# A change to a kernel

A Trainium2 kernel in raw Bass. Each change is traced through the code before it is run; then its result is given, and at the end why.

## The kernel

This version passes the check below. Parts that the changes do not touch are left out, as marked.

~~~python
from contextlib import ExitStack
import concourse.bass as bass
from concourse import mybir
F32 = mybir.dt.float32
F32R = mybir.dt.float32r
F16 = mybir.dt.float16
BF16 = mybir.dt.bfloat16
ALU = mybir.AluOpType
ACT = mybir.ActivationFunctionType
AX = mybir.AxisListType
P = 128
MASKED = -3.0e38
LN_EPS = 1e-5
LN_B_EPS = 1e-3
TINY = 1e-30
UNIT_ROWS = [(0, 1), (2,), (3,)]
NU = len(UNIT_ROWS)
SCORE_AT = {0: 0, 1: 256, 2: 0, 3: 0}
SCORE_N = {0: 256, 1: 256, 2: 384, 3: 512}
def unit_blocks(u):
    return [(i, j) for i in UNIT_ROWS[u] for j in range(i + 1)]
def hybrid_kernel(nc, x_in, a_wq, a_wk, a_wv, a_wo, b_wq, b_wk, b_wv, b_wo, gamma, beta,
                  f_win, f_bin, f_w1, f_b1, f_w2, f_b2, f_wout, f_bout, out):
    B, S, D = x_in.shape
    H, _, E = b_wq.shape
    O = a_wq.shape[0]
    M, INNER = f_w1.shape
    QB = S // P
    NT = B * QB
    OC = O // P
    HP = H // 2
    PAIRS = B * HP
    J = INNER // 2
    SLOTS = 2 * HP
    assert D == P and S == 4 * P and 2 * E == P and 2 * M == P and H * E == O
    with ExitStack() as ctx:
        def sb(name, shape, dt=F32):
            return ctx.enter_context(nc.sbuf_tensor(name, shape, dt))
        sems = {}
        def sem(name):
            if name not in sems:
                sems[name] = ctx.enter_context(nc.semaphore(name))
            return sems[name]
        def wait(eng, name, count):
            if isinstance(count, int) and count <= 0:
                return
            eng.wait_ge(sem(name), count)
        bank = [ctx.enter_context(nc.psum_tensor(f"bank{i}", [P, 512], F32)) for i in range(8)]
        ident = sb("ident", [P, P])
# ... lines 50 to 80 left out
        yt = sb("yt", [P, B * S])
        xt_hi = sb("xt_hi", [P, B * S], F32R)
        xt_lo = sb("xt_lo", [P, B * S], F32R)
        prob = [sb(f"prob{u}", [P, 512]) for u in range(NU)]
        prob_t_hi = [sb(f"prob_t_hi{u}", [P, 512], F16) for u in range(NU)]
        prob_t_lo = [sb(f"prob_t_lo{u}", [P, 512], F16) for u in range(NU)]
        def split_product(pe, dst, lhs_hi, lhs_lo, rhs_hi, rhs_lo, start=True, stop=True):
            pe.matmul(dst, lhs_hi, rhs_hi, start=start, stop=False)
            pe.matmul(dst, lhs_hi, rhs_lo, start=False, stop=False)
            return pe.matmul(dst, lhs_lo, rhs_hi, start=False, stop=stop)
        def scores(pe, dst, u, g_hi, g_lo, x_hi, x_lo, at):
            for i in UNIT_ROWS[u]:
                c, n = SCORE_AT[i], SCORE_N[i]
                split_product(pe, dst[:, c:c + n], g_hi[:, i * P:(i + 1) * P], g_lo[:, i * P:(i + 1) * P],
                              x_hi[:, bass.ds(at, n)], x_lo[:, bass.ds(at, n)], stop=False)
                last = pe.matmul(dst[:, c + i * P:c + (i + 1) * P], ident_bf[:, :], mask_bf[:, :],
                                 start=False, stop=True)
            return last
        def row_maxima(dve, src, u, neg_max):
            for i in UNIT_ROWS[u]:
                c = SCORE_AT[i]
                last = dve.tensor_reduce(neg_max[:, i:i + 1], src[:, c:c + (i + 1) * P], AX.X, ALU.max,
                                         negate=True)
            return last
        def exponentials(act, src, u, neg_max, sums):
            at = 0
            for i in UNIT_ROWS[u]:
                c, n = SCORE_AT[i], (i + 1) * P
                last = act.activation(prob[u][:, at:at + n], src[:, c:c + n], ACT.Exp,
                                      bias=neg_max[:, i:i + 1], accum_out=sums[:, i:i + 1])
                at += n
            return last
        def transposes(pe, dst, src, n):
            for k in range(n):
                last = pe.transpose(dst[:, k * P:(k + 1) * P], src[:, k * P:(k + 1) * P], ident[:, :])
            return last
        def weighted_values(pe, dst, u, v_hi, v_lo):
            k = 0
            for i, j in unit_blocks(u):
                blk = slice(k * P, (k + 1) * P)
                pe.matmul(dst(i), prob_t_hi[u][:, blk], v_hi(j), start=(j == 0), stop=False)
                pe.matmul(dst(i), prob_t_hi[u][:, blk], v_lo(j), start=False, stop=False)
                last = pe.matmul(dst(i), prob_t_lo[u][:, blk], v_hi(j), start=False, stop=(j == i))
                k += 1
            return last
        def prepare_loads_scalar(act):
            for dst, src in a_loads:
                act.dma_start(dst, src).then_inc(sem(LOADED_A), 16)
        def prepare_loads_sync(sp):
            for dst, src in b_loads:
                sp.dma_start(dst, src).then_inc(sem(LOADED_B), 16)
            sp.wait_ge(sem("b2_zeroed"), 1)
            for dst, src in f_loads:
                sp.dma_start(dst, src).then_inc(sem(LOADED_F), 16)
# ... lines 135 to 180 left out
        def prepare_scalar(act):
            act.wait_ge(sem("qk_a_ps"), 1)
            act.activation(qk_a[:, :], bank[0][:, 0:P], ACT.Copy, scale=float(O) ** -0.5).then_inc(sem("qk_a"), 1)
            act.wait_ge(sem("qk_a"), 1)
            act.copy(qk_a_hi[:, :], qk_a[:, :]).then_inc(sem("qk_a_hi"), 1)
            for k in range(2):
                act.wait_ge(sem("wqk_b_t_ps"), k + 1)
                act.copy(wq_b_t[:, 4 * k:4 * k + 4, :], bank[3 + k][:, :]).then_inc(sem("wq_b_t"), 1)
            act.wait_ge(sem(LOADED_F), ALL_F)
            act.copy(win_hi[:, :], win2[:, :, :]).then_inc(sem("win_hi"), 1)
            for k in range(4):
                act.wait_ge(sem("qk_b_ps"), k + 1)
# ... lines 193 to 195 left out
                act.wait_ge(sem("qk_b"), k + 1)
                act.copy(qk_b_parts[:, hs, 0, :], qk_b[:, hs, :]).then_inc(sem("qk_b_hi"), 1)
            act.wait_ge(sem("wv_b_scaled"), 1)
            act.copy(wv_b_hi[:, :], wv_b[:, :, :]).then_inc(sem("wv_b_hi"), 1)
            act.wait_ge(sem("wo_b_scaled"), 1)
            act.copy(wo_b_parts[:, :, 0, :], wo_b[:, :, :]).then_inc(sem("wo_b_hi"), 1)
        def prepare_vector(dve):
            dve.wait_ge(sem("qk_a_hi"), 1)
# ... lines 204 to 217 left out
            dve.tensor_tensor(win_lo[:, :], win2[:, :, :].rearrange("p a m -> p (a m)"), win_hi[:, :].bitcast(F32),
                              ALU.subtract).then_inc(sem("win_lo"), 1)
            dve.wait_ge(sem("largest_all"), 1)
            dve.tensor_scalar_max(scale_up[:, :], largest_all[:, :], TINY).then_inc(sem("scale_up"), 1)
# ... lines 222 to 230 left out
            for k in range(4):
                dve.wait_ge(sem("qk_b_hi"), k + 1)
                hs = slice(k // 2 * 8 + k % 2, k // 2 * 8 + 8, 2)
                dve.tensor_tensor(qk_b_parts[:, hs, 1, :], qk_b[:, hs, :], qk_b_parts[:, hs, 0, :].bitcast(F32),
                                  ALU.subtract).then_inc(sem("qk_b_lo"), 1)
            dve.wait_ge(sem("wv_b_hi"), 1)
            dve.tensor_tensor(wv_b_lo[:, :], wv_b[:, :, :].rearrange("p h e -> p (h e)"), wv_b_hi[:, :].bitcast(F32),
                              ALU.subtract).then_inc(sem("wv_b_lo"), 1)
            dve.wait_ge(sem("wo_b_hi"), 1)
            dve.tensor_tensor(wo_b_parts[:, :, 1, :], wo_b[:, :, :], wo_b_parts[:, :, 0, :].bitcast(F32),
                              ALU.subtract).then_inc(sem("wo_b_lo"), 1)
        class Norm:
            def __init__(self, name, eps):
                self.name, self.eps = name, eps
                self.stats = sb(f"{name}_stats", [P, QB, 6])
                self.mean_var = sb(f"{name}_mean_var", [P, QB, 2])
                self.neg_mean = sb(f"{name}_neg_mean", [P, QB])
                self.var_eps = sb(f"{name}_var_eps", [P, QB])
                self.rstd = sb(f"{name}_rstd", [P, QB])
                self.y = sb(f"{name}_y", [P, QB, P])
                self.settle = sb(f"{name}_settle", [P, 2])
            def tokens(self):
                return self.y[:, :, :].rearrange("p a d -> p (a d)")
        def norm_statistics(dve, norm, src, n):
            for i in range(QB):
                last = dve.bn_stats(norm.stats[:, i, :], src(i))
            last.then_inc(sem(f"{norm.name}_st"), 1)
            wait(dve, f"{norm.name}_y", n)
            wait(dve, f"{norm.name}_st", n + 1)
            dve.memset(norm.settle[:, 0:1], 0.0)
            for i in range(QB):
                last = dve.bn_aggr(norm.mean_var[:, i, :], norm.stats[:, i, :])
            last.then_inc(sem(f"{norm.name}_mv"), 1)
        def norm_apply(pool, norm, src, n, free=()):
            name = norm.name
            wait(pool, f"{name}_mv", n + 1)
            pool.tensor_tensor(norm.neg_mean[:, :], norm.mean_var[:, :, 0], minus_one[:, :], ALU.mult)\
                .then_inc(sem(f"{name}_small"), 1)
            pool.tensor_tensor(norm.var_eps[:, :], norm.mean_var[:, :, 1], norm.eps[:, :], ALU.add)\
                .then_inc(sem(f"{name}_small"), 1)
            wait(pool, f"{name}_small", 3 * n + 2)
            pool.tensor_tensor(norm.rstd[:, :], norm.var_eps[:, :], rs_power[:, :], ALU.pow)\
                .then_inc(sem(f"{name}_small"), 1)
            for s, c in free:
                wait(pool, s, c)
            wait(pool, f"{name}_small", 3 * n + 3)
            pool.tensor_tensor(norm.settle[:, 1:2], minus_one[:, 0:1], minus_one[:, 0:1], ALU.mult)
            for i in range(QB):
                last = pool.tensor_scalar(norm.y[:, i, :], src(i), norm.neg_mean[:, i:i + 1], norm.rstd[:, i:i + 1],
                                          ALU.add, ALU.mult)
            last.then_inc(sem(f"{name}_y"), 1)
        ffn_norm = Norm("fn", ln_eps)
# ... lines 283 to 287 left out
        x_next = sb("x_next", [P, QB, P])
        x_attn = sb("x_attn", [P, QB, P])
        x_ffn = sb("x_ffn", [P, QB, P])
        x_done = sb("x_done", [P, QB, P])
        def seq(b):
            return bass.ds(b * QB, QB)
        def ffn_project_pe(pe, bk, n, before=()):
            wait(pe, f"fn_y", n + 1)
            for s, c in before:
                wait(pe, s, c)
            transposes(pe, bk, ffn_norm.tokens(), QB)\
                .then_inc(sem("f_xt_ps"), 1)
        def ffn_s_pe(pe, bk, n):
            wait(pe, "f_xt_lo", n + 1)
            split_product(pe, bk[:, :], win_hi[:, :], win_lo[:, :], ffn_x_hi[:, :], ffn_x_lo[:, :])\
                .then_inc(sem("f_s_ps"), 1)
        def ffn_out_pe(pe, bk, n):
            wait(pe, "f_add", J * n + J)
            for i in range(QB):
                last = pe.matmul(bk[:, i * P:(i + 1) * P], ffn_g[:, i * P:(i + 1) * P], wout2[:, :],
                                 start=True, stop=True)
            last.then_inc(sem("f_o_ps"), 1)
        def ffn_xhi_act(act, bk, n):
            wait(act, "f_xt_ps", n + 1)
            wait(act, "f_s_ps", n)
            act.copy(ffn_x_hi[:, :], bk[:, :]).then_inc(sem("f_xt_hi"), 1)
        def ffn_xlo_dve(dve, bk, n):
            wait(dve, "f_xt_hi", n + 1)
            dve.tensor_tensor(ffn_x_lo[:, :], bk[:, :], ffn_x_hi[:, :].bitcast(F32), ALU.subtract)\
                .then_inc(sem("f_xt_lo"), 1)
        def ffn_s_act(act, bk, n):
            wait(act, "f_s_ps", n + 1)
            wait(act, "f_relu", J * n)
            act.activation(ffn_s[:, :], bk[:, :], ACT.Identity, bias=bin_2[:, 0:1]).then_inc(sem("f_s"), 1)
        def ffn_relu_act(act, n, j):
            if j == 0:
                wait(act, "f_s", n + 1)
            wait(act, "f_add", J * n + max(j - RELUS + 1, 0))
            act.activation(ffn_relu[:, j % RELUS, :], ffn_s[:, :], ACT.Relu, bias=b1_2[:, j:j + 1],
                           scale=w1_2[:, j:j + 1]).then_inc(sem("f_relu"), 1)
        def ffn_add_dve(dve, n, j):
            wait(dve, "f_relu", J * n + j + 1)
            if j == 0:
                wait(dve, "f_o_ps", n)
                dve.tensor_scalar(ffn_g[:, :], ffn_relu[:, 0, :], w2_2[:, 0:1], b2_2[:, 0:1], ALU.mult, ALU.add)\
                    .then_inc(sem("f_add"), 1)
            else:
                wait(dve, "f_add", J * n + j)
                dve.scalar_tensor_tensor(out=ffn_g[:, :], in0=ffn_relu[:, j % RELUS, :], scalar=w2_2[:, j:j + 1],
                                         in1=ffn_g[:, :], op0=ALU.mult, op1=ALU.add)\
                    .then_inc(sem("f_add"), 1)
        def ffn_xb_pool(pool, n, x_written):
            wait(pool, "f_x2", n)
            wait(pool, *x_written)
            pool.tensor_tensor(ffn_xb[:, :, :], x_ffn[:, :, :], bout_sb[:, :].unsqueeze(1).broadcast_to([P, QB, P]), ALU.add)\
                .then_inc(sem("f_xb"), 1)
        def ffn_x_dve(dve, bk, n, free=()):
            wait(dve, "f_o_ps", n + 1)
            wait(dve, "f_xb", n + 1)
            wait(dve, "kept", 16 * n)
            for s, c in free:
                wait(dve, s, c)
            dve.tensor_tensor(x_done[:, :, :], bk[:, :].rearrange("p (a d) -> p a d", d=P), ffn_xb[:, :, :], ALU.add)\
                .then_inc(sem("f_x2"), 1)
        at_norm = Norm("at", ln_eps)
        b_norm = Norm("bn", ln_eps)
        at_x = sb("at_x", [P, S])
        at_x_hi = sb("at_x_hi", [P, S], F32R)
        at_x_lo = sb("at_x_lo", [P, S], F32R)
        at_g_hi = sb("at_g_hi", [P, S], F32R)
        at_g_lo = sb("at_g_lo", [P, S], F32R)
        at_v_hi = sb("at_v_hi", [P, QB, P], F16)
        at_v_lo = sb("at_v_lo", [P, QB, P], F16)
        at_neg_max = sb("at_neg_max", [P, QB])
        at_sum = sb("at_sum", [P, QB])
        at_rsum = sb("at_rsum", [P, QB])
        at_scale = sb("at_scale", [P, QB])
        SC, TR, GX, UO, FB = bank[0:3], bank[3:5], bank[5], bank[6], bank[7]
        FFN_S_AT = 0
        def holds(step, first, last):
            return not isinstance(step, int) or first <= step <= last
        def front_sync(sp, b):
            if holds(b, 2, B + 1):
                wait(sp, "f_x2", b - 1)
                sp.dma_start(x_sb[:, seq(b - 2), :], x_done[:, :, :]).then_inc(sem("kept"), 16)
            if holds(b, -2, B - 3):
                wait(sp, "at_y", b + 2)
                sp.dma_start(x_next[:, :, :], x_tiles[:, seq(b + 2), :]).then_inc(sem("x_next_in"), 16)
            if holds(b, 0, B - 1):
                wait(sp, "at_x2", b)
                sp.dma_start(x_attn[:, :, :], x_tiles[:, seq(b), :]).then_inc(sem("x_in"), 16)
        def front_tensor(pe, b):
            attn, ffn, done = holds(b, 0, B - 1), holds(b, 1, B), holds(b, 2, B + 1)
            n, m = b, b - 1
            if attn:
                wait(pe, "at_y", n + 1)
                wait(pe, "bn_xt_lo", n - 2)
                transposes(pe, GX, at_norm.tokens(), QB).then_inc(sem("at_xt_ps"), 1)
                wait(pe, "at_x", n + 1)
                wait(pe, "at_x2", n)
                for i in range(QB):
                    last = pe.matmul(UO[:, i * P:(i + 1) * P], at_x[:, i * P:(i + 1) * P], vo_a[:, :],
                                     start=True, stop=True)
                last.then_inc(sem("at_v_ps"), 1)
            if attn:
                wait(pe, "at_x_lo", n + 1)
                split_product(pe, GX[:, :], qk_a_hi[:, :], qk_a_lo[:, :], at_x_hi[:, :], at_x_lo[:, :])\
                    .then_inc(sem("at_g_ps"), 1)
            if ffn:
                ffn_project_pe(pe, FB, m, before=[("f_x2", m)])
            if attn:
                wait(pe, "at_g_lo", n + 1)
            for u in range(NU):
                if attn:
                    wait(pe, "at_p", NU * (n - 1) + u + 1)
                    scores(pe, SC[u], u, at_g_hi, at_g_lo, at_x_hi, at_x_lo, 0).then_inc(sem("at_s"), 1)
                if ffn and u == FFN_S_AT:
                    ffn_s_pe(pe, FB, m)
            if done:
                wait(pe, "bn_y", b - 1)
                if isinstance(b, int):
                    wait(pe, "at_g_lo", min(b + 1, B))
                transposes(pe, GX, b_norm.tokens(), QB).then_inc(sem("bn_xt_ps"), 1)
            if attn:
                for u in range(NU):
                    wait(pe, "at_p", NU * n + u + 1)
                    wait(pe, "at_pt_lo", NU * n + (u - 1 if u == 2 else 0))
                    transposes(pe, TR[u % 2], prob[u], len(unit_blocks(u))).then_inc(sem("at_pt"), 1)
                wait(pe, "at_v_lo", n + 1)
                for u in range(NU):
                    wait(pe, "at_pt_lo", NU * n + u + 1)
                    weighted_values(pe, lambda i: UO[:, i * P:(i + 1) * P], u,
                                    lambda j: at_v_hi[:, j, :], lambda j: at_v_lo[:, j, :])\
                        .then_inc(sem("at_pv"), 1)
            if ffn:
                ffn_out_pe(pe, FB, m)
        def front_scalar(act, b):
            attn, ffn, done = holds(b, 0, B - 1), holds(b, 1, B), holds(b, 2, B + 1)
            n, m = b, b - 1
            def relus(*js):
                if ffn:
                    for j in js:
                        ffn_relu_act(act, m, j)
            if attn:
                wait(act, "at_xt_ps", n + 1)
                wait(act, "at_v_ps", n)
                act.copy(at_x[:, :], GX[:, :]).then_inc(sem("at_x"), 1)
                wait(act, "at_s", NU * n)
                act.copy(at_x_hi[:, :], GX[:, :]).then_inc(sem("at_x_hi"), 1)
                wait(act, "at_v_ps", n + 1)
                act.copy(at_v_hi[:, :, :], UO[:, :]).then_inc(sem("at_v_hi"), 1)
                wait(act, "at_g_ps", n + 1)
                act.copy(at_g_hi[:, :], GX[:, :]).then_inc(sem("at_g_hi"), 1)
            if ffn:
                ffn_xhi_act(act, FB, m)
            if ffn:
                ffn_s_act(act, FB, m)
            relus(0, 1)
            for u in range(NU):
                if attn:
                    wait(act, "at_m", NU * n + u + 1)
                    if u == 0:
                        wait(act, "at_rsum", n)
                    exponentials(act, SC[u], u, at_neg_max, at_sum).then_inc(sem("at_p"), 1)
                relus(2 + u)
            for u in range(NU):
                if attn:
                    wait(act, "at_pt", NU * n + u + 1)
                    wait(act, "at_pv", NU * (n - 1) + u + 1)
                    w = len(unit_blocks(u)) * P
                    act.copy(prob_t_hi[u][:, 0:w], TR[u % 2][:, 0:w]).then_inc(sem("at_pt_hi"), 1)
                relus(5 + u)
            if done:
                k = b - 2
                wait(act, "bn_xt_ps", k + 1)
                act.copy(yt[:, bass.ds(k * S, S)], GX[:, :]).then_inc(sem("bn_yt"), 1)
                act.copy(xt_hi[:, bass.ds(k * S, S)], GX[:, :]).then_inc(sem("bn_xt_hi"), 1)
        def front_vector(dve, b):
            k = b - 2
            norm, attn, ffn, done = (holds(b, -1, B - 2), holds(b, 0, B - 1), holds(b, 1, B), holds(b, 2, B + 1))
            n, m = b, b - 1
            def adds(*js):
                if ffn:
                    for j in js:
                        ffn_add_dve(dve, m, j)
            if attn:
                wait(dve, "at_x_hi", n + 1)
                dve.tensor_tensor(at_x_lo[:, :], GX[:, :], at_x_hi[:, :].bitcast(F32), ALU.subtract)\
                    .then_inc(sem("at_x_lo"), 1)
            if attn:
                wait(dve, "at_v_hi", n + 1)
                dve.tensor_tensor(at_v_lo[:, :, :], UO[:, :].rearrange("p (a d) -> p a d", d=P), at_v_hi[:, :, :],
                                  ALU.subtract).then_inc(sem("at_v_lo"), 1)
            if done:
                ffn_x_dve(dve, FB, k, free=[("bn_y", k)])
                wait(dve, "f_x2", k + 1)
                norm_statistics(dve, b_norm, lambda i: x_done[:, i, :], k)
            if norm:
                wait(dve, "x_next_in", 16 * (n + 2))
                norm_statistics(dve, at_norm, lambda i: x_next[:, i, :], n + 1)
            if attn:
                wait(dve, "at_g_hi", n + 1)
                dve.tensor_tensor(at_g_lo[:, :], GX[:, :], at_g_hi[:, :].bitcast(F32), ALU.subtract)\
                    .then_inc(sem("at_g_lo"), 1)
            if ffn:
                ffn_xlo_dve(dve, FB, m)
            adds(0)
            for u in range(NU):
                if attn:
                    wait(dve, "at_s", NU * n + u + 1)
                    row_maxima(dve, SC[u], u, at_neg_max).then_inc(sem("at_m"), 1)
                adds(1 + u)
            for u in range(NU):
                if attn:
                    wait(dve, "at_pt_hi", NU * n + u + 1)
                    w = len(unit_blocks(u)) * P
                    dve.tensor_tensor(prob_t_lo[u][:, 0:w], TR[u % 2][:, 0:w], prob_t_hi[u][:, 0:w], ALU.subtract)\
                        .then_inc(sem("at_pt_lo"), 1)
                adds(4 + u)
            if attn:
                wait(dve, "at_p", NU * n + NU)
                dve.reciprocal(at_rsum[:, :], at_sum[:, :]).then_inc(sem("at_rsum"), 1)
                wait(dve, "at_rsum", n + 1)
                dve.tensor_scalar(at_scale[:, :], at_rsum[:, :], scale_up[:, 0:1], None, ALU.mult)\
                    .then_inc(sem("at_scale"), 1)
            if done:
                wait(dve, "bn_xt_hi", k + 1)
                dve.tensor_tensor(xt_lo[:, bass.ds(k * S, S)], GX[:, :],
                                  xt_hi[:, bass.ds(k * S, S)].bitcast(F32), ALU.subtract)\
                    .then_inc(sem("bn_xt_lo"), 1)
            adds(7)
            if attn:
                wait(dve, "at_scale", n + 1)
                wait(dve, "at_pv", NU * n + NU)
                wait(dve, "x_in", 16 * (n + 1))
                wait(dve, "f_xb", n)
                for i in range(QB):
                    last = dve.scalar_tensor_tensor(out=x_ffn[:, i, :], in0=UO[:, i * P:(i + 1) * P],
                                                    scalar=at_scale[:, i:i + 1], in1=x_attn[:, i, :],
                                                    op0=ALU.mult, op1=ALU.add)
                last.then_inc(sem("at_x2"), 1)
                wait(dve, "at_x2", n + 1)
                norm_statistics(dve, ffn_norm, lambda i: x_ffn[:, i, :], n)
        def front_gpsimd(pool, b):
            norm, attn, ffn = holds(b, -1, B - 2), holds(b, 0, B - 1), holds(b, 1, B)
            n, m = b, b - 1
            if norm:
                norm_apply(pool, at_norm, lambda i: x_next[:, i, :], n + 1, free=[("at_xt_ps", n + 1)])
            if ffn:
                ffn_xb_pool(pool, m, ("at_x2", m + 1))
            if attn:
                norm_apply(pool, ffn_norm, lambda i: x_ffn[:, i, :], n, free=[("f_xt_ps", n)])
            if ffn:
                norm_apply(pool, b_norm, lambda i: x_done[:, i, :], m, free=[("bn_xt_ps", m)])
        NS = 2 * NU
        staging = ExitStack()
        def staged(name, shape):
            return staging.enter_context(nc.sbuf_tensor(name, shape, F32))
        wq_a = staged("wq_a", [P, OC, P])
        wk_a = staged("wk_a", [P, OC, P])
        wv_a = staged("wv_a", [P, OC, P])
        wo_a = staged("wo_a", [P, O])
        wq_b = staged("wq_b", [P, H, E])
        wk_b = staged("wk_b", [P, H, E])
        wv_b = staged("wv_b", [P, H, E])
        wo_b = staged("wo_b", [P, HP, P])
        wo_a_t = staged("wo_a_t", [P, OC, P])
        wq_b_t = staged("wq_b_t", [P, HP, P])
        wk_b_t = staged("wk_b_t", [P, HP, P])
        qk_b = staged("qk_b", [P, H, P])
        staging.close()
        LOADED_A, LOADED_B, LOADED_F = "load_a", "load_b", "load_f"
# ... lines 560 to 567 left out
        f_loads = [(win2[:, 0, :], f_win), (win2[:, 1, :], f_win),
# ... lines 569 to 577 left out
                   (bout_sb[:, :], f_bout.rearrange("(o d) -> o d", o=1).broadcast_to([P, P]))]
        x_tiles = x_in.rearrange("b (n p) d -> p (b n) d", p=P)
        out_tiles = out.rearrange("b (n p) d -> p (b n) d", p=P)
        ALL_A, ALL_B, ALL_F = (16 * len(v) for v in (a_loads, b_loads, f_loads))
        qk_now = [sb(f"qk_now{h}", [P, 2, P], F32R) for h in range(2)]
        wo_now = sb("wo_now", [P, 2, P], F32R)
        xv_now = sb("xv_now", [P, 2, P], F32R)
        g_hi = [at_g_hi, sb("g_hi1", [P, S], F32R)]
        g_lo = [at_g_lo, sb("g_lo1", [P, S], F32R)]
        v_hi = sb("v_hi", [P, SLOTS * QB * P], F16)
        v_lo = sb("v_lo", [P, SLOTS * QB * P], F16)
        RELUS = 4
# ... lines 590 to 595 left out
        CT, GB, MB = bank[5], bank[6], bank[7]
        VSLICES = 2 * QB
        def lagged(t, s, lag):
            return (t, s - lag) if s >= lag else (t - 1, s - lag + NS)
        def exists(t):
            return not isinstance(t, int) or t >= 0
        def x_at(t):
            return t // HP * S
        def v_slot_at(t):
            return t % SLOTS * (QB * P)
        def v_dst(buf, k):
            whole = buf[:, :].rearrange("p (s r) -> p s r", r=QB * P)
            slot = k // VSLICES % 2 * HP + k % 2 * (HP // 2)
            return whole[:, bass.ds(slot, HP // 2), bass.ds(k % VSLICES // 2 * P, P)]
        def raw(ap):
            return ap.bitcast(F32)
        def keys_sync(sp, t, h):
            sp.dma_start(raw(qk_now[h][:, :, :]), raw(qk_b_parts[:, bass.ds((2 * t + h) % H, 1), :, :]))\
                .then_inc(sem(f"qk_in{h}"), 16)
        def values_sync(sp, k):
            wait(sp, "v_ps", k)
            at = k // 2 * P
            sp.dma_start(raw(xv_now[:, 0, :]), raw(xt_hi[:, bass.ds(at, P)])).then_inc(sem("xv_in"), 16)
            sp.dma_start(raw(xv_now[:, 1, :]), raw(xt_lo[:, bass.ds(at, P)])).then_inc(sem("xv_in"), 16)
        def values_tensor(pe, k, busy):
            wait(pe, "xv_in", 32 * (k + 1))
            wait(pe, *busy)
            half = bass.ds(k % 2 * 512, 512)
            split_product(pe, MB[:, :], xv_now[:, 0, :], xv_now[:, 1, :], wv_b_hi[:, half], wv_b_lo[:, half])\
                .then_inc(sem("v_ps"), 1)
        def values_scalar(act, k):
            wait(act, "v_ps", k + 1)
            act.copy(v_dst(v_hi, k), MB[:, :].rearrange("p (s c) -> p s c", c=P)).then_inc(sem("v_hi"), 1)
        def values_vector(dve, k):
            wait(dve, "v_hi", k + 1)
            dve.tensor_tensor(v_dst(v_lo, k), MB[:, :].rearrange("p (s c) -> p s c", c=P), v_dst(v_hi, k),
                              ALU.subtract).then_inc(sem("v_lo"), 1)
        def keys_tensor(pe, t, h):
            wait(pe, f"qk_in{h}", 16 * (t + 1))
            if h == 0:
                wait(pe, "g_lo1", t)
            else:
                wait(pe, "g_lo0", t + 1)
            split_product(pe, GB[:, :], qk_now[h][:, 0, :], qk_now[h][:, 1, :],
                          xt_hi[:, bass.ds(x_at(t), S)], xt_lo[:, bass.ds(x_at(t), S)])\
                .then_inc(sem(f"g_ps{h}"), 1)
        def keys_scalar(act, t, h):
            wait(act, f"g_ps{h}", t + 1)
            act.copy(g_hi[h][:, :], GB[:, :]).then_inc(sem(f"g_hi{h}"), 1)
        def keys_vector(dve, t, h):
            wait(dve, f"g_hi{h}", t + 1)
            dve.tensor_tensor(g_lo[h][:, :], GB[:, :], g_hi[h][:, :].bitcast(F32), ALU.subtract)\
                .then_inc(sem(f"g_lo{h}"), 1)
        def heads_tensor(pe, t, fresh=True, vslice=True, next_pair=True):
            for s in range(NS):
# ... lines 651 to 654 left out
                if fresh:
                    if u == 0:
                        wait(pe, f"g_lo{h}", t + 1)
                    if exists(t3):
                        wait(pe, f"p{s3}", t3 + 1)
                    scores(pe, SC[u], u, g_hi[h], g_lo[h], xt_hi, xt_lo, x_at(t)).then_inc(sem(f"s{s}"), 1)
                if exists(t2) and (fresh or s < 2):
                    wait(pe, f"p{s2}", t2 + 1)
# ... lines 663 to 696 left out
        def heads_scalar(act, t, fresh=True, vslice=True, next_pair=True):
            for s in range(NS):
# ... lines 699 to 709 left out
                if s == 4 and exists(t - 1):
                    wait(act, "ctx_t_ps", t)
                    wait(act, "y_ps", t - 1)
                    act.copy(ctx_t_hi[:, :], MB[:, :]).then_inc(sem("ctx_t_hi"), 1)
                if exists(t2) and (fresh or s < 2):
                    wait(act, f"pt{s2}", t2 + 1)
                    if exists(t5):
                        wait(act, f"pv{s5}", t5 + 1)
                    w = len(unit_blocks(s2 % NU)) * P
                    act.copy(prob_t_hi[s2 % NU][:, 0:w], TR[s2 % 2][:, 0:w]).then_inc(sem(f"pt_hi{s2}"), 1)
                if fresh:
                    wait(act, f"m{s}", t + 1)
# ... lines 722 to 726 left out
        def heads_vector(dve, t, fresh=True, vslice=True, next_pair=True):
            for s in range(NS):
# ... lines 729 to 740 left out
                if exists(t2) and (fresh or s < 2):
                    wait(dve, f"pt_hi{s2}", t2 + 1)
                    w = len(unit_blocks(s2 % NU)) * P
                    dve.tensor_tensor(prob_t_lo[s2 % NU][:, 0:w], TR[s2 % 2][:, 0:w], prob_t_hi[s2 % NU][:, 0:w],
                                      ALU.subtract).then_inc(sem(f"pt_lo{s2}"), 1)
                if s == 0 and exists(t - 2):
                    output_vector(dve, t - 2)
# ... lines 748 to 764 left out
        def output_vector(dve, t):
            wait(dve, "y_ps", t + 1)
            at = bass.ds(x_at(t), S)
            dve.tensor_tensor(yt[:, at], MB[:, :], yt[:, at], ALU.add).then_inc(sem("y_acc"), 1)
        y_norm = Norm("yn", ln_b_eps)
        y_now, y_tok, y_gb = at_x, at_norm.y, b_norm.y
        x_beta = sb("x_beta", [P, QB, P])
        YB, FK = bank[0], bank[1]
        def back_sync(sp, b):
            if holds(b, 0, B - 1):
                wait(sp, "x_beta", b)
                wait(sp, "kept", 16 * B)
                sp.dma_start(x_attn[:, :, :], x_sb[:, seq(b), :]).then_inc(sem("x_in"), 16)
            if holds(b, 2, B + 1):
                wait(sp, "f_x2", B + b - 1)
                sp.dma_start(out_tiles[:, seq(b - 2), :], x_done[:, :, :]).then_inc(sem("kept"), 16)
        def back_tensor(pe, b):
            r = B + b - 2
            if holds(b, 2, B + 1):
                ffn_project_pe(pe, FK, r, before=[("f_x2", r)])
            if holds(b, 0, B - 1):
                wait(pe, "y_now", b + 1)
                wait(pe, "y_tok", b)
                transposes(pe, YB, y_now, QB).then_inc(sem("y_tok_ps"), 1)
            if holds(b, 2, B + 1):
                ffn_s_pe(pe, FK, r)
                ffn_out_pe(pe, FK, r)
        def back_scalar(act, b):
# ... lines 793 to 795 left out
            if holds(b, 0, B - 1):
                wait(act, "y_tok_ps", b + 1)
                wait(act, "yn_y", b)
                act.copy(y_tok[:, :, :], YB[:, :]).then_inc(sem("y_tok"), 1)
            if holds(b, 2, B + 1):
                ffn_s_act(act, FK, r)
                for j in range(J):
                    ffn_relu_act(act, r, j)
            if holds(b, 0, B - 2):
                y_now_scalar(act, b + 1)
        def y_now_scalar(act, b):
            wait(act, "y_tok_ps", b)
            act.copy(y_now[:, :], yt[:, bass.ds(b * S, S)]).then_inc(sem("y_now"), 1)
        def back_vector(dve, b):
            r = B + b - 2
            if holds(b, 1, B):
                wait(dve, "yn_y", b)
                dve.tensor_tensor(y_gb[:, :, :], y_norm.y[:, :, :],
                                  gamma_sb[:, :].unsqueeze(1).broadcast_to([P, QB, P]), ALU.mult)\
                    .then_inc(sem("y_gb"), 1)
            if holds(b, 2, B + 1):
                ffn_xlo_dve(dve, FK, r)
            if holds(b, 0, B - 1):
                wait(dve, "y_tok", b + 1)
                norm_statistics(dve, y_norm, lambda i: y_tok[:, i, :], b)
            if holds(b, 1, B):
                wait(dve, "y_gb", b)
                wait(dve, "x_beta", b)
                wait(dve, "f_xb", B + b - 1)
                dve.tensor_tensor(x_ffn[:, :, :], y_gb[:, :, :], x_beta[:, :, :], ALU.add).then_inc(sem("y_x2"), 1)
                wait(dve, "y_x2", b)
                norm_statistics(dve, ffn_norm, lambda i: x_ffn[:, i, :], r + 1)
            if holds(b, 2, B + 1):
                for j in range(J):
                    ffn_add_dve(dve, r, j)
                ffn_x_dve(dve, FK, r)
        def back_gpsimd(pool, b):
            r = B + b - 2
            if holds(b, 0, B - 1):
                norm_apply(pool, y_norm, lambda i: y_tok[:, i, :], b, free=[("y_gb", b)])
            if holds(b, 1, B):
                norm_apply(pool, ffn_norm, lambda i: x_ffn[:, i, :], r + 1, free=[("f_xt_ps", r + 1)])
            if holds(b, 0, B - 1):
                wait(pool, "y_x2", b)
                wait(pool, "x_in", 16 * (B + b + 1))
                pool.tensor_tensor(x_beta[:, :, :], x_attn[:, :, :], beta_sb[:, :].unsqueeze(1).broadcast_to([P, QB, P]),
                                   ALU.add).then_inc(sem("x_beta"), 1)
            if holds(b, 1, B):
                ffn_xb_pool(pool, r + 1, ("y_x2", b))
        block = ctx.enter_context(nc.Block())
        def over_steps(eng, body, first, loop, last):
            for b in range(first, loop[0]):
                body(eng, b)
            with eng.Fori(*loop) as b:
                body(eng, b)
            for b in range(loop[1], last + 1):
                body(eng, b)
        def over_front(eng, body):
            over_steps(eng, body, -1, (3, B - 1), B + 1)
        def over_back(eng, body):
            over_steps(eng, body, 0, (2, B - 1), B + 1)
        def over_pairs(eng, body):
            body(eng, 0)
            body(eng, 1)
            with eng.Fori(2, PAIRS - HP) as t:
                body(eng, t)
            with eng.Fori(PAIRS - HP, PAIRS - 1) as t:
                body(eng, t, vslice=False)
            body(eng, PAIRS - 1, vslice=False, next_pair=False)
        @block.sync
        def _(sp):
            prepare_loads_sync(sp)
            sp.wait_ge(sem("qk_b_lo"), 4)
            for h in range(2):
                keys_sync(sp, 0, h)
            sp.wait_ge(sem("wo_b_lo"), 1)
            over_steps(sp, front_sync, -2, (3, B - 2), B + 1)
            wait(sp, "bn_xt_lo", B)
            with sp.Fori(0, VSLICES) as k:
                values_sync(sp, k)
            def body(sp, t, vslice=True, next_pair=True):
                if vslice:
                    values_sync(sp, t + VSLICES)
                if next_pair:
                    for h in range(2):
                        wait(sp, f"g_ps{h}", t + 1)
                        keys_sync(sp, t + 1, h)
                wait(sp, "y_ps", t)
                sp.dma_start(raw(wo_now[:, :, :]), raw(wo_b_parts[:, bass.ds(t % HP, 1), :, :]))\
                    .then_inc(sem("wo_in"), 16)
            over_pairs(sp, body)
            over_back(sp, back_sync)
            sp.wait_ge(sem("kept"), 16 * 2 * B)
        @block.gpsimd
        def _(pool):
            prepare_gpsimd(pool)
            pool.wait_ge(sem(LOADED_F), ALL_F)
            over_front(pool, front_gpsimd)
            over_back(pool, back_gpsimd)
        @block.tensor
        def _(pe):
# ... lines 897 to 902 left out
            pe.wait_ge(sem("wv_b_lo"), 1)
            pe.wait_ge(sem("bn_xt_lo"), B)
            with pe.Fori(0, VSLICES) as k:
                values_tensor(pe, k, ("v_lo", k))
# ... lines 907 to 911 left out
        def _(act):
            prepare_loads_scalar(act)
            prepare_scalar(act)
            over_front(act, front_scalar)
            with act.Fori(0, VSLICES) as k:
                values_scalar(act, k)
            keys_scalar(act, 0, 0)
            over_pairs(act, heads_scalar)
            heads_scalar(act, PAIRS, fresh=False, vslice=False, next_pair=False)
            act.wait_ge(sem("y_acc"), PAIRS)
            y_now_scalar(act, 0)
            over_back(act, back_scalar)
        @block.vector
        def _(dve):
            prepare_vector(dve)
            over_front(dve, front_vector)
            with dve.Fori(0, VSLICES) as k:
                values_vector(dve, k)
            keys_vector(dve, 0, 0)
            over_pairs(dve, heads_vector)
            heads_vector(dve, PAIRS, fresh=False, vslice=False, next_pair=False)
            output_vector(dve, PAIRS - 1)
            over_back(dve, back_vector)
_INS = ['L0_attn_a_in_features', 'L0_attn_a_w_q', 'L0_attn_a_w_k', 'L0_attn_a_w_v', 'L0_attn_a_w_o',
# ... lines 936 to 938 left out
def kernel(**inputs):
# ... lines 940 to 944 left out
    for name in _INS:
        a = np.ascontiguousarray(inputs[name])
        arrays[f"in_{name}"] = a
        args.append(nc.dram_tensor(f"in_{name}", a.shape, mybir.dt.from_np(a.dtype), kind="ExternalInput").ap())
    shape = inputs[_INS[0]].shape
    args.append(nc.dram_tensor("out_x", shape, F32, kind="ExternalOutput").ap())
# ... lines 951 to 954 left out
~~~

## The check

Each version is built for the chip and then run in the instruction-level simulator with its race detector on. The run must end, and the outputs must be finite and agree with the reference within bounds. A version can fail by a data race, a semaphore race, a deadlock, NaN or inf, wrong values, a read of memory that it has not written, or a refusal by the build. The simulator fills memory that was never written with NaN and refuses most reads of bytes that still belong to an earlier tile.

## Change 1, to the kernel above

~~~diff
--- before.py
+++ after.py
@@ -363,182 +363,180 @@
         at_rsum = sb("at_rsum", [P, QB])
         at_scale = sb("at_scale", [P, QB])
         SC, TR, GX, UO, FB = bank[0:3], bank[3:5], bank[5], bank[6], bank[7]
-        FFN_S_AT = 0
         def holds(step, first, last):
             return not isinstance(step, int) or first <= step <= last
+        def front_parts(b):
+            return (holds(b, -1, B - 2), holds(b, 0, B - 1), holds(b, 1, B), holds(b, 2, B + 1), holds(b, 3, B + 2))
         def front_sync(sp, b):
+            if holds(b, 0, B - 1):
+                wait(sp, "at_x2", b)
+                sp.dma_start(x_attn[:, :, :], x_tiles[:, seq(b), :]).then_inc(sem("x_in"), 16)
+            if holds(b, -2, B - 3):
+                wait(sp, "at_y", b + 2)
+                sp.dma_start(x_next[:, :, :], x_tiles[:, seq(b + 2), :]).then_inc(sem("x_next_in"), 16)
             if holds(b, 2, B + 1):
                 wait(sp, "f_x2", b - 1)
                 sp.dma_start(x_sb[:, seq(b - 2), :], x_done[:, :, :]).then_inc(sem("kept"), 16)
-            if holds(b, -2, B - 3):
-                wait(sp, "at_y", b + 2)
-                sp.dma_start(x_next[:, :, :], x_tiles[:, seq(b + 2), :]).then_inc(sem("x_next_in"), 16)
-            if holds(b, 0, B - 1):
-                wait(sp, "at_x2", b)
-                sp.dma_start(x_attn[:, :, :], x_tiles[:, seq(b), :]).then_inc(sem("x_in"), 16)
         def front_tensor(pe, b):
-            attn, ffn, done = holds(b, 0, B - 1), holds(b, 1, B), holds(b, 2, B + 1)
-            n, m = b, b - 1
-            if attn:
-                wait(pe, "at_y", n + 1)
-                wait(pe, "bn_xt_lo", n - 2)
+            norm, attn, ffn_1, ffn_2, turn = front_parts(b)
+            if attn:
+                wait(pe, "at_y", b + 1)
+                wait(pe, "bn_xt_lo", b - 3)
                 transposes(pe, GX, at_norm.tokens(), QB).then_inc(sem("at_xt_ps"), 1)
-                wait(pe, "at_x", n + 1)
-                wait(pe, "at_x2", n)
+                wait(pe, "at_x", b + 1)
+                wait(pe, "at_x2", b)
                 for i in range(QB):
                     last = pe.matmul(UO[:, i * P:(i + 1) * P], at_x[:, i * P:(i + 1) * P], vo_a[:, :],
                                      start=True, stop=True)
                 last.then_inc(sem("at_v_ps"), 1)
-            if attn:
-                wait(pe, "at_x_lo", n + 1)
+                wait(pe, "at_x_lo", b + 1)
                 split_product(pe, GX[:, :], qk_a_hi[:, :], qk_a_lo[:, :], at_x_hi[:, :], at_x_lo[:, :])\
                     .then_inc(sem("at_g_ps"), 1)
-            if ffn:
-                ffn_project_pe(pe, FB, m, before=[("f_x2", m)])
-            if attn:
-                wait(pe, "at_g_lo", n + 1)
+                wait(pe, "at_g_lo", b + 1)
             for u in range(NU):
                 if attn:
-                    wait(pe, "at_p", NU * (n - 1) + u + 1)
+                    wait(pe, "at_p", NU * (b - 1) + u + 1)
                     scores(pe, SC[u], u, at_g_hi, at_g_lo, at_x_hi, at_x_lo, 0).then_inc(sem("at_s"), 1)
-                if ffn and u == FFN_S_AT:
-                    ffn_s_pe(pe, FB, m)
-            if done:
-                wait(pe, "bn_y", b - 1)
-                if isinstance(b, int):
-                    wait(pe, "at_g_lo", min(b + 1, B))
+                if u == 1 and ffn_2:
+                    ffn_out_pe(pe, FB, b - 2)
+            if turn:
+                wait(pe, "bn_y", b - 2)
                 transposes(pe, GX, b_norm.tokens(), QB).then_inc(sem("bn_xt_ps"), 1)
-            if attn:
+            for u in range(NU):
+                if attn:
+                    wait(pe, "at_p", NU * b + u + 1)
+                    wait(pe, "at_pt_lo", NU * b + (u - 1 if u == 2 else 0))
+                    transposes(pe, TR[u % 2], prob[u], len(unit_blocks(u))).then_inc(sem("at_pt"), 1)
+                if u == 0 and ffn_1:
+                    ffn_project_pe(pe, FB, b - 1, before=[("f_x2", b - 1)])
+            if ffn_1:
+                ffn_s_pe(pe, FB, b - 1)
+            if attn:
+                wait(pe, "at_v_lo", b + 1)
                 for u in range(NU):
-                    wait(pe, "at_p", NU * n + u + 1)
-                    wait(pe, "at_pt_lo", NU * n + (u - 1 if u == 2 else 0))
-                    transposes(pe, TR[u % 2], prob[u], len(unit_blocks(u))).then_inc(sem("at_pt"), 1)
-                wait(pe, "at_v_lo", n + 1)
-                for u in range(NU):
-                    wait(pe, "at_pt_lo", NU * n + u + 1)
+                    wait(pe, "at_pt_lo", NU * b + u + 1)
                     weighted_values(pe, lambda i: UO[:, i * P:(i + 1) * P], u,
                                     lambda j: at_v_hi[:, j, :], lambda j: at_v_lo[:, j, :])\
                         .then_inc(sem("at_pv"), 1)
-            if ffn:
-                ffn_out_pe(pe, FB, m)
         def front_scalar(act, b):
-            attn, ffn, done = holds(b, 0, B - 1), holds(b, 1, B), holds(b, 2, B + 1)
-            n, m = b, b - 1
+            norm, attn, ffn_1, ffn_2, turn = front_parts(b)
             def relus(*js):
-                if ffn:
-                    for j in js:
-                        ffn_relu_act(act, m, j)
-            if attn:
-                wait(act, "at_xt_ps", n + 1)
-                wait(act, "at_v_ps", n)
+                for j in js:
+                    if ffn_1 if j < J // 2 else ffn_2:
+                        ffn_relu_act(act, b - 1 if j < J // 2 else b - 2, j)
+            relus(4)
+            if attn:
+                wait(act, "at_xt_ps", b + 1)
+                wait(act, "at_v_ps", b)
                 act.copy(at_x[:, :], GX[:, :]).then_inc(sem("at_x"), 1)
-                wait(act, "at_s", NU * n)
+                wait(act, "at_s", NU * b)
                 act.copy(at_x_hi[:, :], GX[:, :]).then_inc(sem("at_x_hi"), 1)
-                wait(act, "at_v_ps", n + 1)
+            relus(5)
+            if attn:
+                wait(act, "at_v_ps", b + 1)
                 act.copy(at_v_hi[:, :, :], UO[:, :]).then_inc(sem("at_v_hi"), 1)
-                wait(act, "at_g_ps", n + 1)
+            relus(6)
+            if attn:
+                wait(act, "at_g_ps", b + 1)
                 act.copy(at_g_hi[:, :], GX[:, :]).then_inc(sem("at_g_hi"), 1)
-            if ffn:
-                ffn_xhi_act(act, FB, m)
-            if ffn:
-                ffn_s_act(act, FB, m)
-            relus(0, 1)
+            relus(7)
             for u in range(NU):
                 if attn:
-                    wait(act, "at_m", NU * n + u + 1)
+                    wait(act, "at_m", NU * b + u + 1)
                     if u == 0:
-                        wait(act, "at_rsum", n)
+                        wait(act, "at_rsum", b)
                     exponentials(act, SC[u], u, at_neg_max, at_sum).then_inc(sem("at_p"), 1)
-                relus(2 + u)
+            if turn:
+                wait(act, "bn_xt_ps", b - 2)
+                act.copy(yt[:, bass.ds((b - 3) * S, S)], GX[:, :]).then_inc(sem("bn_yt"), 1)
+                act.copy(xt_hi[:, bass.ds((b - 3) * S, S)], GX[:, :]).then_inc(sem("bn_xt_hi"), 1)
             for u in range(NU):
                 if attn:
-                    wait(act, "at_pt", NU * n + u + 1)
-                    wait(act, "at_pv", NU * (n - 1) + u + 1)
+                    wait(act, "at_pt", NU * b + u + 1)
+                    wait(act, "at_pv", NU * (b - 1) + u + 1)
                     w = len(unit_blocks(u)) * P
                     act.copy(prob_t_hi[u][:, 0:w], TR[u % 2][:, 0:w]).then_inc(sem("at_pt_hi"), 1)
-                relus(5 + u)
-            if done:
-                k = b - 2
-                wait(act, "bn_xt_ps", k + 1)
-                act.copy(yt[:, bass.ds(k * S, S)], GX[:, :]).then_inc(sem("bn_yt"), 1)
-                act.copy(xt_hi[:, bass.ds(k * S, S)], GX[:, :]).then_inc(sem("bn_xt_hi"), 1)
+                if u == 1 and ffn_1:
+                    ffn_xhi_act(act, FB, b - 1)
+            if ffn_1:
+                ffn_s_act(act, FB, b - 1)
+            relus(0, 1, 2, 3)
         def front_vector(dve, b):
-            k = b - 2
-            norm, attn, ffn, done = (holds(b, -1, B - 2), holds(b, 0, B - 1), holds(b, 1, B), holds(b, 2, B + 1))
-            n, m = b, b - 1
+            norm, attn, ffn_1, ffn_2, turn = front_parts(b)
             def adds(*js):
-                if ffn:
-                    for j in js:
-                        ffn_add_dve(dve, m, j)
-            if attn:
-                wait(dve, "at_x_hi", n + 1)
+                for j in js:
+                    if ffn_1 if j < J // 2 else ffn_2:
+                        ffn_add_dve(dve, b - 1 if j < J // 2 else b - 2, j)
+            if norm:
+                wait(dve, "x_next_in", 16 * (b + 2))
+                norm_statistics(dve, at_norm, lambda i: x_next[:, i, :], b + 1)
+            if attn:
+                wait(dve, "at_x_hi", b + 1)
                 dve.tensor_tensor(at_x_lo[:, :], GX[:, :], at_x_hi[:, :].bitcast(F32), ALU.subtract)\
                     .then_inc(sem("at_x_lo"), 1)
-            if attn:
-                wait(dve, "at_v_hi", n + 1)
+            adds(4)
+            if attn:
+                wait(dve, "at_v_hi", b + 1)
                 dve.tensor_tensor(at_v_lo[:, :, :], UO[:, :].rearrange("p (a d) -> p a d", d=P), at_v_hi[:, :, :],
                                   ALU.subtract).then_inc(sem("at_v_lo"), 1)
-            if done:
-                ffn_x_dve(dve, FB, k, free=[("bn_y", k)])
-                wait(dve, "f_x2", k + 1)
-                norm_statistics(dve, b_norm, lambda i: x_done[:, i, :], k)
-            if norm:
-                wait(dve, "x_next_in", 16 * (n + 2))
-                norm_statistics(dve, at_norm, lambda i: x_next[:, i, :], n + 1)
-            if attn:
-                wait(dve, "at_g_hi", n + 1)
+            adds(5)
+            if attn:
+                wait(dve, "at_g_hi", b + 1)
                 dve.tensor_tensor(at_g_lo[:, :], GX[:, :], at_g_hi[:, :].bitcast(F32), ALU.subtract)\
                     .then_inc(sem("at_g_lo"), 1)
-            if ffn:
-                ffn_xlo_dve(dve, FB, m)
-            adds(0)
+            adds(6, 7)
             for u in range(NU):
                 if attn:
-                    wait(dve, "at_s", NU * n + u + 1)
+                    wait(dve, "at_s", NU * b + u + 1)
                     row_maxima(dve, SC[u], u, at_neg_max).then_inc(sem("at_m"), 1)
-                adds(1 + u)
+                if u == 1 and ffn_2:
+                    ffn_x_dve(dve, FB, b - 2, free=[("bn_y", b - 2)])
+            if ffn_2:
+                wait(dve, "f_x2", b - 1)
+                norm_statistics(dve, b_norm, lambda i: x_done[:, i, :], b - 2)
             for u in range(NU):
                 if attn:
-                    wait(dve, "at_pt_hi", NU * n + u + 1)
+                    wait(dve, "at_pt_hi", NU * b + u + 1)
                     w = len(unit_blocks(u)) * P
                     dve.tensor_tensor(prob_t_lo[u][:, 0:w], TR[u % 2][:, 0:w], prob_t_hi[u][:, 0:w], ALU.subtract)\
                         .then_inc(sem("at_pt_lo"), 1)
-                adds(4 + u)
-            if attn:
-                wait(dve, "at_p", NU * n + NU)
+                if u == 0 and turn:
+                    wait(dve, "bn_xt_hi", b - 2)
+                    dve.tensor_tensor(xt_lo[:, bass.ds((b - 3) * S, S)], GX[:, :],
+                                      xt_hi[:, bass.ds((b - 3) * S, S)].bitcast(F32), ALU.subtract)\
+                        .then_inc(sem("bn_xt_lo"), 1)
+                if u == 1 and ffn_1:
+                    ffn_xlo_dve(dve, FB, b - 1)
+            if attn:
+                wait(dve, "at_p", NU * b + NU)
                 dve.reciprocal(at_rsum[:, :], at_sum[:, :]).then_inc(sem("at_rsum"), 1)
-                wait(dve, "at_rsum", n + 1)
+                wait(dve, "at_rsum", b + 1)
                 dve.tensor_scalar(at_scale[:, :], at_rsum[:, :], scale_up[:, 0:1], None, ALU.mult)\
                     .then_inc(sem("at_scale"), 1)
-            if done:
-                wait(dve, "bn_xt_hi", k + 1)
-                dve.tensor_tensor(xt_lo[:, bass.ds(k * S, S)], GX[:, :],
-                                  xt_hi[:, bass.ds(k * S, S)].bitcast(F32), ALU.subtract)\
-                    .then_inc(sem("bn_xt_lo"), 1)
-            adds(7)
-            if attn:
-                wait(dve, "at_scale", n + 1)
-                wait(dve, "at_pv", NU * n + NU)
-                wait(dve, "x_in", 16 * (n + 1))
-                wait(dve, "f_xb", n)
+            adds(0)
+            if attn:
+                wait(dve, "at_scale", b + 1)
+                wait(dve, "at_pv", NU * b + NU)
+                wait(dve, "x_in", 16 * (b + 1))
+                wait(dve, "f_xb", b)
                 for i in range(QB):
                     last = dve.scalar_tensor_tensor(out=x_ffn[:, i, :], in0=UO[:, i * P:(i + 1) * P],
                                                     scalar=at_scale[:, i:i + 1], in1=x_attn[:, i, :],
                                                     op0=ALU.mult, op1=ALU.add)
                 last.then_inc(sem("at_x2"), 1)
-                wait(dve, "at_x2", n + 1)
-                norm_statistics(dve, ffn_norm, lambda i: x_ffn[:, i, :], n)
+                wait(dve, "at_x2", b + 1)
+                norm_statistics(dve, ffn_norm, lambda i: x_ffn[:, i, :], b)
+            adds(1, 2, 3)
         def front_gpsimd(pool, b):
-            norm, attn, ffn = holds(b, -1, B - 2), holds(b, 0, B - 1), holds(b, 1, B)
-            n, m = b, b - 1
+            norm, attn, ffn_1, ffn_2, turn = front_parts(b)
             if norm:
-                norm_apply(pool, at_norm, lambda i: x_next[:, i, :], n + 1, free=[("at_xt_ps", n + 1)])
-            if ffn:
-                ffn_xb_pool(pool, m, ("at_x2", m + 1))
-            if attn:
-                norm_apply(pool, ffn_norm, lambda i: x_ffn[:, i, :], n, free=[("f_xt_ps", n)])
-            if ffn:
-                norm_apply(pool, b_norm, lambda i: x_done[:, i, :], m, free=[("bn_xt_ps", m)])
+                norm_apply(pool, at_norm, lambda i: x_next[:, i, :], b + 1, free=[("at_xt_ps", b + 1)])
+            if ffn_2:
+                norm_apply(pool, b_norm, lambda i: x_done[:, i, :], b - 2, free=[("bn_xt_ps", b - 2)])
+            if ffn_1:
+                ffn_xb_pool(pool, b - 1, ("at_x2", b))
+            if attn:
+                norm_apply(pool, ffn_norm, lambda i: x_ffn[:, i, :], b, free=[("f_xt_ps", b)])
         NS = 2 * NU
         staging = ExitStack()
         def staged(name, shape):
@@ -851,7 +849,7 @@
             for b in range(loop[1], last + 1):
                 body(eng, b)
         def over_front(eng, body):
-            over_steps(eng, body, -1, (3, B - 1), B + 1)
+            over_steps(eng, body, -1, (4, B - 1), B + 2)
         def over_back(eng, body):
             over_steps(eng, body, 0, (2, B - 1), B + 1)
         def over_pairs(eng, body):
@@ -869,7 +867,7 @@
             for h in range(2):
                 keys_sync(sp, 0, h)
             sp.wait_ge(sem("wo_b_lo"), 1)
-            over_steps(sp, front_sync, -2, (3, B - 2), B + 1)
+            over_steps(sp, front_sync, -2, (3, B - 2), B + 2)
             wait(sp, "bn_xt_lo", B)
             with sp.Fori(0, VSLICES) as k:
                 values_sync(sp, k)
~~~

### Trace

1. The diff, hunk by hunk.
- `FFN_S_AT` is removed and `front_parts(b)` added: norm on -1..B-2, attn 0..B-1, ffn_1 1..B, ffn_2 2..B+1, turn 3..B+2.
- `front_sync`: same three DMAs, order now x_attn, x_next, x_sb.
- `front_tensor`: `ffn_out_pe` (FB) moves to step b for tokens b-2, after scores u=1; the GX transpose of `b_norm` moves to `turn` (tokens b-3); the `at_g_lo` min wait goes; `ffn_project_pe` follows the probability transpose u=0, `ffn_s_pe` follows the transposes.
- `front_scalar`: relus 4..7 run in the next step; the yt/xt_hi copies follow the exponentials; `ffn_xhi_act` follows pt_hi u=1.
- `front_vector`: at_norm statistics first, adds split, `ffn_x_dve` after row maxima u=1, xt_lo after pt_lo u=0.
- `front_gpsimd`: order at_norm, b_norm (b-2), ffn_xb (b-1), ffn_norm (b).
- Loop bounds: front (4, B-1) to B+2; sync (3, B-2) to B+2.

2. Loop bounds. The symbolic front steps run 4..B-2, where all five parts hold. Step B-1 drops norm, B drops attn, B+1 drops ffn_1, B+2 keeps turn only. First trips -1..3 are integers. Sync symbolic steps 3..B-3 have all three DMAs; B+2 does nothing. B is not printed; the old bounds already ask for several steps. If B were 4, `range(-1, 4)` and `range(3, 7)` would both hold step 3. HP is 8 (`wq_b_t[:, 4*k:4*k+4]` for two k, `half` of 512 in O), but B appears only as the batch dimension. The name `d1 ... r8` does not settle it. Both old `(3, B-2)` and PAIRS loops work with B=8. At least B≥5 is needed here, and the old sync bound (3, B-2) already needs B≥5 to avoid repeating step 3.

3. GX (bank 5). Step b on TensorE: at transposes, g product, b_norm transposes (tokens b-3).
- at transposes at b overwrite the previous b_norm transpose of step b-1, tokens b-4, read by DVE as xt_lo. `wait(pe, "bn_xt_lo", b - 3)`: tokens 0..b-4 are b-3 increments. Closed; the scalar copies precede xt_lo by `bn_xt_hi`.
- b_norm transposes at b overwrite g, read by ACT at_g_hi and DVE at_g_lo. PE waited `at_g_lo` b+1 in the same step when attn holds. At step B and beyond no g is written, and step B-1 already waited B. The dropped min wait is thus covered. At steps B..B+2, does the second turn transpose wait for the first's readers?

4. Tail turns: steps B, B+1, B+2 transpose tokens B-3, B-2, B-1 into GX. With attn false, `bn_xt_lo` is not waited. Step B's transposes overwrite the GX from step B-1's turn (tokens B-4). The only wait is `wait(pe, "bn_y", b - 2)`. Does bn_y order it? bn_y number b-2 comes from pool `norm_apply(b_norm, b-2 tokens)` with count: in step s, n = s-2, increments to s-1. So bn_y = b-2 is produced in pool step b-1, with `free=[("bn_xt_ps", b-3)]`. That only waits for the transposes to be done, not for their readers. Other chain: norm_apply waits `bn_mv` b-2, from DVE step b-1's statistics of token b-3, which precede DVE's xt_lo of step b-1 in program order. So bn_y b-2 does not imply the xt_lo of step b-1 (token b-4).

5. Other PE waits in step B before the turn: `ffn_2` at u=1: `ffn_out_pe(pe, FB, B-2)` waits `f_add` J*(B-2)+J, from adds(7) in DVE step B. DVE step B is after DVE step B-1 in program order, and step B-1 contains xt_lo for token B-4. The add's wait completes in order on a strict-FIFO engine. So step B's turn follows xt_lo of step B-1: the adds(7) of step B increments f_add to its total only after the earlier xt_lo was issued. Completion: ScalarE and VectorE queues are stated as strict FIFO; between them DVE also waits on its own semaphores. Adds in step B wait f_relu. Scalar's copies precede xt_lo through bn_xt_hi.

Does a race detector take the later same-engine increment as covering the earlier access? The passing code relies on such things too, e.g. `wait(pe, "bn_y", ...)` chains; the old code's tail did transposes after `bn_y` with at_g_lo B. In the old tail at step B+1, xt_lo of step B precedes statistics for the next token? Old: done in step b has `ffn_x_dve`, statistics, later xt_lo; next step's statistics follow that xt_lo, so bn_y b-1 covers it through DVE program order. Same reliance, so the model accepts in-order engine completion.

6. Step B+1: ffn_2 holds (2..B+1), so `ffn_out_pe(B-1)` waits f_add 8B from DVE step B+1, which is after xt_lo of step B. Closed likewise. Step B+2: ffn_2 false. The PE has only `wait(pe, "bn_y", B)`. bn_y = B comes from pool step B+1, token B-1, waiting bn_mv B, from DVE step B+1's `norm_statistics(b_norm, B-1)`. In DVE step B+1 the order is: row maxima loop with ffn_x_dve, statistics, then the loop containing `if u == 0 and turn:` xt_lo of token B-2. So the statistics precede xt_lo of token B-2, and nothing between them and PE's transposes requires xt_lo or the ACT copies of token B-2.

7. What else could order step B+2's transposes (token B-1) after the reads of GX by ACT (yt, xt_hi) and DVE (xt_lo) for token B-2? Pool's norm_apply for token B-1 has `free=[("bn_xt_ps", B-1)]`: token B-2's transposes (the (B-1)th increment) done. It then writes y and increments bn_y to B. PE sees bn_y ≥ B and writes GX. ACT at that moment runs two 512-wide PSUM copies after bn_xt_ps B-1, then DVE xt_lo. Pool's work after the same signal: a wait, one small multiply, four [P,128] tensor_scalars. Both are released by the same bn_xt_ps event with no edge between them. In step B+2 the PE performs nothing else first: attn false, ffn_1 false, ffn_2 false.

8. Check of the removed wait. The old `at_g_lo` min wait does not involve xt_lo; in the old code the DVE order covered it, since `done` held for ffn_x and xt_lo in the same step. The new code puts xt_lo a step later, so that cover is lost only in step B+2. Does ACT program order help? PE step B+2 waits nothing from ACT. So the write of GX, bank 5 on all quadrants, is unordered with ACT/DVE reads of the same bank.

9. Could it merely be timed safely? The Pool writes of 4×128 elements plus dispatch versus ACT's two copies of about 600 ns each followed by DVE's subtract: similar or longer on the reading side. A detector of unordered accesses reports it regardless of timing.

10. Remaining places, FB: step b `ffn_out_pe` (b-2) at u=1 overwrites f_s, read by ACT's ffn_s in step b-1; f_add 8(b-1) covers this. `ffn_project_pe` waits `f_x2` b-1, produced by `ffn_x_dve(b-2)` in the same step. Closed.
- relus(4..7) in step b read ffn_s of b-2; ffn_s_act for b-1 comes later in the same step. `wait(act, "f_relu", J*n)` counts to 8(b-1). Closed.
- ffn_xb: `ffn_xb_pool(b-1)` waits f_x2 b-1, so ffn_xb is free; DVE's x_ffn write waits f_xb b. Closed. x_done: `ffn_x_dve` waits kept 16(b-2) and bn_y b-2. Closed.
- Deadlock: Pool step b's b_norm needs DVE's f_x2, which needs f_out, f_add 4..7 and f_xb of b-2 from step b-1. `free bn_xt_ps b-2` is PE's turn in step b, which waits bn_y b-2 from step b-1. PE's f_project then waits fn_y b from step b-1. No cycle. DVE's ffn_xlo needs f_xt_hi, on ACT after pt_hi u=1; PE transposes u=2 need at_pt_lo u=0 (+1), DVE before it. DVE xt_lo after pt_lo u=0 waits on bn_xt_hi, ACT earlier. No cycle.
- prob_t, UO and SC keep their waits.
- Sync: x_attn waits at_x2 b; x_next waits at_y b+2, pool step b. x_sb waits f_x2 b-1 of step b. No DVE item of step b needs a later sync item out of order: the next step's x_next DMA stands behind x_sb only. Closed.

11. Weighing. The only fault found is the last step's transposes into GX, unordered with the copies and subtract of the previous token, certain on every schedule as a missing order. Wrong values could follow from it, but the race would be reported first. The forecast is a data race on bank 5.

Verdict before the run: it fails with a data race (chance of passing: 8 in 100).

### Result

The version failed with a data race.

~~~text
PsumBankConflict: PSUM bank conflict (core 0): PE WRITE(bank5) and the earlier DVE READ(bank5) both use PSUM bank 5, partitions 0-31, and nothing orders them: the earlier instruction is DVE instruction #450 and engine PE is only synchronized with DVE instructions through #449.
Prior Instruction I-4179 : DVE TensorTensor wait:S[bn_xt_hi]>=7 out=[dt.float32r@xt_lo_set+3072:[[4096, 128], [1, 512]]] in=[dt.float32@bank5_set:[[512, 128], [1, 512]], dt.float32@xt_hi_set+3072:[[4096, 128], [1, 512]]] op=AluOpType.subtract  update:S[bn_xt_lo]++1
Current Instruction I-1487 :  PE Matmult wait:S[bn_y]>=8 out=[dt.float32@bank5_set:[[512, 128], [1, 128]]] in=[dt.float32@ident_set:[[128, 128], [1, 128]], dt.float32@bn_y_set:[[512, 128], [1, 128]]] start_tensor_calc=True stop_tensor_calc=True is_transpose=True tile_size=(128, 128) tile_position=(0, 0) 
~~~

## Trying a fix

Step 6 found this fault. `bn_y` >= 8 is `b - 2` at PE step 10, hence B = 8; DVE's `bn_xt_hi` >= 7 is step 9's subtract of token 6, offset 3072 = 6*512. The turn needs that subtract finished, counted by `bn_xt_lo`.

~~~diff
--- before.py
+++ after.py
@@ -401,4 +401,5 @@
                     ffn_out_pe(pe, FB, b - 2)
             if turn:
+                wait(pe, "bn_xt_lo", b - 3)
                 wait(pe, "bn_y", b - 2)
                 transposes(pe, GX, b_norm.tokens(), QB).then_inc(sem("bn_xt_ps"), 1)
~~~

Before token b-3 enters bank 5, tokens 0 to b-4 have made b-3 increments of `bn_xt_lo`; each follows ACT's copies through `bn_xt_hi`. DVE makes the last one in step b-1, needing only earlier transposes, so no cycle arises. The next increment needs this turn's `bn_xt_ps`, so the count cannot race. In attention steps the wait repeats an earlier one. A second hidden fault in the reordered FFN or the back half is the remaining risk. Chance of passing: 90 in 100.

The patched version passed the check.

The run confirms that the patched version passes; it was not run on a chip. The patch cures the fault: in step 10 the turn waits for `bn_xt_lo` 7, the earlier token's last read of bank 5. The wait is new order only there. Attention steps already make it, and in steps B and B+1 the `f_add` waits imply it. The changed schedule stays whole, and no other place to mend shows. The try's "needing only earlier transposes" is too narrow: DVE reaches that subtract only after its other waits of step b-1, but none of them needs PE's turn in step b, so there is still no cycle.

## Why change 1 failed

The checker's rule decides the case: a write to a PSUM bank needs an order after another engine's read of it in the same quadrant, and `bn_y` gives PE only the DVE work through the statistics it counts. In the earlier kernel statistics and subtract shared a `done` step, so the next token's statistics came after the previous subtract.

The Trainium skill's PSUM page adds that a TensorE write overlapping a VectorE read in one bank and quadrant raises `PSUM_COLLISION` and spoils the read, so a chip is exposed too. Whether they overlap in time was not run.

The trace in hindsight. The forecast was right; step 6 decided it, and step 7 ruled out Pool's `free` wait and any other PE work in step B+2.

Step 4, "The only wait is `wait(pe, "bn_y", b - 2)`", is false for step B: `ffn_out_pe` first waits `f_add` for 8(B-1), as step 5 itself corrects.

Step 10, "stands behind x_sb only", is false: x_attn of step b+1 stands in between. It waits `at_x2` b+1 from DVE step b, and DVE reads that x_next in step b+2, so no cycle follows.

Step 2, "already needs B≥5 to avoid repeating step 3", names the wrong step: with B = 4 the sync bounds give `range(-2, 3)` and then `range(2, ...)`, which both hold step 2.

Step 9's timing is a guess. The first result settles step 5's doubt: the first conflict came in step B+2, with earlier DVE work counted as ordered. The patched version passed with that one order added, so no second fault lay behind it in this check.

To carry over. When a pipeline change moves the reader of a shared PSUM bank to a later step than the work whose semaphore used to cover it, check the drain steps one by one, with the disabled branches' waits taken out. In each, the waits that remain must, directly or through a chain of signals, put the write after every other engine's read of the bank in a quadrant that the write touches, not merely after an earlier instruction of the same step.
